# Rescheduling the dense projection work, the quantised-row staging, the V evacuation and the odd-pair attention beats in a fused layernorm, attention and int8 FFN block kernel

A Trainium2 kernel in raw Bass for eight cores, reviewed for correctness before it was run.

## The reference

~~~python
import numpy as np
import jax
import jax.numpy as jnp
def _softmax(x, axis=-1):
    return jax.nn.softmax(x, axis=axis)
def _gelu(x):
    return jax.nn.gelu(x, approximate=True)
def _silu(x):
    return jax.nn.silu(x)
def _sigmoid(x):
    return jax.nn.sigmoid(x)
def _layernorm(x, axis=-1, eps=1e-5):
    m = jnp.mean(x, axis=axis, keepdims=True)
    v = jnp.var(x, axis=axis, keepdims=True)
    return (x - m) / jnp.sqrt(v + eps)
def _scatter_add(tgt, idx, src, axis=0):
    return tgt.at[idx].add(src)
def _segment_sum(src, seg, n):
    return jax.ops.segment_sum(src, seg, n)
kernel_name = 'mk_prb_d1_jaxref_1024_5dbbf7'
def setup_inputs(seed: int = 0):
    np.random.seed(seed)
    _w = jnp.asarray
    def _L0_attn_setup():
        import jax, jax.numpy as jnp
        import numpy as np
        B, S, E = (4, 2048, 1024)
        H = 16
        D = E // H
        WIN = 512
        def _sliding_window_attention(q, k, v, win):
            b, h, s, d = q.shape
            nb = s // win
            scale = 1.0 / jnp.sqrt(jnp.float32(d))
            qb = q.reshape(b, h, nb, win, d)
            kb = k.reshape(b, h, nb, win, d)
            vb = v.reshape(b, h, nb, win, d)
            zpad = jnp.zeros_like(kb[:, :, :1])
            k2 = jnp.concatenate([jnp.concatenate([zpad, kb[:, :, :-1]], axis=2), kb], axis=3)
            v2 = jnp.concatenate([jnp.concatenate([zpad, vb[:, :, :-1]], axis=2), vb], axis=3)
            scores = jnp.einsum('bhnqd,bhnkd->bhnqk', qb, k2) * scale
            qi = jnp.arange(win)[:, None]
            kj = jnp.arange(2 * win)[None, :]
            delta = qi - kj + win
            valid = (delta >= 0) & (delta <= win)
            blk = jnp.arange(nb)[:, None, None]
            valid = valid[None] & (blk * win + (kj[None] - win) >= 0)
            slopes = jnp.exp2(-(jnp.arange(H, dtype=jnp.float32) + 1.0) * 8.0 / H)
            bias = slopes[:, None, None] * delta.astype(jnp.float32)
            scores = jnp.where(valid[None, :, :, :, :][:, None].squeeze(0)[None] if False else valid[None, None], scores + bias[None, :, None], -jnp.inf)
            p = jax.nn.softmax(scores, axis=-1)
            out = jnp.einsum('bhnqk,bhnkd->bhnqd', p, v2)
            return out.reshape(b, h, s, d)
        key = jax.random.key(seed)
        k1, k2, k3 = jax.random.split(key, 3)
        x = jax.random.normal(k1, (B, S, E), dtype=jnp.float32)
        w_in = jax.random.normal(k2, (3 * E, E), dtype=jnp.float32) * 0.02
        w_out = jax.random.normal(k3, (E, E), dtype=jnp.float32) * 0.02
        return {'x': x, 'w_in': w_in, 'w_out': w_out}
    _L0_attn_in = _L0_attn_setup()
    def _L0_ffn_setup():
        import jax, jax.numpy as jnp
        import numpy as np
        B, S, IN, OUT = (4, 8192, 1024, 1024)
        EPS = 1e-06
        def _xla_quantized_matmul(x2d, weight_q, weight_scale):
            amax = jnp.max(jnp.abs(x2d), axis=-1, keepdims=True)
            x_scale = jnp.maximum(amax, EPS) / 127.0
            x_q = jnp.clip(jnp.round(x2d / x_scale), -128, 127).astype(jnp.int8)
            acc = jax.lax.dot_general(x_q, weight_q, (((1,), (1,)), ((), ())), preferred_element_type=jnp.int32)
            return acc.astype(jnp.float32) * x_scale * weight_scale[None, :]
        key = jax.random.key(seed)
        k1, k2, k3, k4 = jax.random.split(key, 4)
        x = jax.random.normal(k1, (B, S, IN), dtype=jnp.float32)
        weight_q = jax.random.randint(k2, (OUT, IN), -128, 128, dtype=jnp.int32).astype(jnp.int8)
        weight_scale = jax.random.uniform(k3, (OUT,), dtype=jnp.float32, minval=0.001, maxval=0.01)
        bias = jax.random.normal(k4, (OUT,), dtype=jnp.float32) * 0.01
        return {'x': x, 'weight_q': weight_q, 'weight_scale': weight_scale, 'bias': bias}
    _L0_ffn_in = _L0_ffn_setup()
    _d = {
        "L0_attn_x": _L0_attn_in["x"],
        "L0_attn_w_in": _L0_attn_in["w_in"],
        "L0_attn_w_out": _L0_attn_in["w_out"],
        "L0_ffn_weight_q": _L0_ffn_in["weight_q"],
        "L0_ffn_weight_scale": _L0_ffn_in["weight_scale"],
        "L0_ffn_bias": _L0_ffn_in["bias"],
    }
    _x0 = _d["L0_attn_x"]
    _d["L0_attn_x"] = jax.random.normal(jax.random.fold_in(jax.random.key(seed), 1), (32, 2048, 1024), dtype=_x0.dtype)
    del _x0
    return _d
def reference(L0_attn_x, L0_attn_w_in, L0_attn_w_out, L0_ffn_weight_q, L0_ffn_weight_scale, L0_ffn_bias):
    def _L0_attn_ref(x, w_in, w_out):
        import jax, jax.numpy as jnp
        import numpy as np
        B, S, E = (4, 2048, 1024)
        H = 16
        D = E // H
        WIN = 512
        def _sliding_window_attention(q, k, v, win):
            b, h, s, d = q.shape
            nb = s // win
            scale = 1.0 / jnp.sqrt(jnp.float32(d))
            qb = q.reshape(b, h, nb, win, d)
            kb = k.reshape(b, h, nb, win, d)
            vb = v.reshape(b, h, nb, win, d)
            zpad = jnp.zeros_like(kb[:, :, :1])
            k2 = jnp.concatenate([jnp.concatenate([zpad, kb[:, :, :-1]], axis=2), kb], axis=3)
            v2 = jnp.concatenate([jnp.concatenate([zpad, vb[:, :, :-1]], axis=2), vb], axis=3)
            scores = jnp.einsum('bhnqd,bhnkd->bhnqk', qb, k2) * scale
            qi = jnp.arange(win)[:, None]
            kj = jnp.arange(2 * win)[None, :]
            delta = qi - kj + win
            valid = (delta >= 0) & (delta <= win)
            blk = jnp.arange(nb)[:, None, None]
            valid = valid[None] & (blk * win + (kj[None] - win) >= 0)
            slopes = jnp.exp2(-(jnp.arange(H, dtype=jnp.float32) + 1.0) * 8.0 / H)
            bias = slopes[:, None, None] * delta.astype(jnp.float32)
            scores = jnp.where(valid[None, :, :, :, :][:, None].squeeze(0)[None] if False else valid[None, None], scores + bias[None, :, None], -jnp.inf)
            p = jax.nn.softmax(scores, axis=-1)
            out = jnp.einsum('bhnqk,bhnkd->bhnqd', p, v2)
            return out.reshape(b, h, s, d)
        b, s, e = x.shape
        qkv = jnp.einsum('bse,fe->bsf', x, w_in)
        q, k, v = jnp.split(qkv, 3, axis=-1)
        def heads(t):
            return t.reshape(b, s, H, D).transpose(0, 2, 1, 3)
        o = _sliding_window_attention(heads(q), heads(k), heads(v), WIN)
        o = o.transpose(0, 2, 1, 3).reshape(b, s, e)
        return jnp.einsum('bse,fe->bsf', o, w_out)
    def _L0_ffn_ref(x, weight_q, weight_scale, bias):
        import jax, jax.numpy as jnp
        import numpy as np
        B, S, IN, OUT = (4, 8192, 1024, 1024)
        EPS = 1e-06
        def _xla_quantized_matmul(x2d, weight_q, weight_scale):
            amax = jnp.max(jnp.abs(x2d), axis=-1, keepdims=True)
            x_scale = jnp.maximum(amax, EPS) / 127.0
            x_q = jnp.clip(jnp.round(x2d / x_scale), -128, 127).astype(jnp.int8)
            acc = jax.lax.dot_general(x_q, weight_q, (((1,), (1,)), ((), ())), preferred_element_type=jnp.int32)
            return acc.astype(jnp.float32) * x_scale * weight_scale[None, :]
        orig_shape = x.shape
        x2d = x.reshape(-1, orig_shape[-1])
        out = _xla_quantized_matmul(x2d, weight_q, weight_scale)
        out = out.reshape(*orig_shape[:-1], out.shape[-1])
        out = out + bias
        return out
    x = L0_attn_x
    xn = _layernorm(x, axis=-1)
    x = x + _L0_attn_ref(xn, L0_attn_w_in, L0_attn_w_out) + _L0_ffn_ref(xn, L0_ffn_weight_q, L0_ffn_weight_scale, L0_ffn_bias)
    return x
~~~

## The kernel before

This version passed the check below.

Parts that the change does not touch are left out, as marked.

~~~python
import numpy as np
import ml_dtypes
import concourse.bass as bass
import concourse.mybir as mybir
from concourse.bass_utils import run_bass_kernel_spmd
from contextlib import ExitStack
F32 = mybir.dt.float32
BF16 = mybir.dt.bfloat16
I8 = mybir.dt.int8
U32 = mybir.dt.uint32
ALU = mybir.AluOpType
AF = mybir.ActivationFunctionType
AX = mybir.AxisListType.X
BF = ml_dtypes.bfloat16
H = 16
E = 1024
TOK = 512
NCORES = 8
SEQ = 2048
SLOPES = [2.0 ** (-(h + 1) * 8.0 / H) for h in range(H)]
MAGIC = 12582912.0
SCALE = 0.125
NE = 7
CENTER = 32.0
NPB = 5
PAIR2 = 3
NXR = 3
ENGS = ("sync", "tensor", "vector", "scalar", "gpsimd")
SEM_OF = {"tensor": "T", "vector": "V", "scalar": "S", "gpsimd": "G"}
TILES = [4, 0, 1, 2, 3]
STEPS = 5
SLOTS = 8
PER_BLOCK = STEPS * SLOTS
PLAN = [
    [("V", 0, 1), ("V", 0, 2), ("V", 0, 3), ("K", 2, 0), ("Q", 2, 0)],
    [("V", 1, 0), ("F", 0, 0), ("P", 0, 0), ("K", 3, 0), ("Q", 3, 0)],
    [("V", 1, 1), ("F", 0, 1), ("P", 0, 1), ("K", 4, 0), ("Q", 4, 0)],
    [("V", 1, 2), ("F", 1, 0), ("P", 1, 0), ("K", 5, 0), ("Q", 5, 0)],
    [("V", 1, 3), ("F", 1, 1), ("P", 1, 1), ("K", 6, 0), ("Q", 6, 0)],
    [("F", 2, 0), ("F", 2, 1), ("P", 2, 0), ("K", 7, 0), ("Q", 7, 0)],
    [("P", 2, 1), ("F", 3, 0), ("P", 3, 0), ("F", 3, 1), ("P", 3, 1)],
    [("K+", 0, 0), ("Q+", 0, 0), ("K+", 1, 0), ("Q+", 1, 0), ("V+", 0, 0)],
]
XN_LOAD = {(0, 0): 0, (1, 0): 1, (2, 0): 2, (3, 0): 3}
XN_STAT = {(1, 1): 0, (2, 1): 1, (3, 1): 2, (4, 1): 3}
XN_NORM = {(1, 2): 0, (2, 2): 1, (3, 2): 2, (4, 2): 3}
XN_AMAX = {(1, 4): 0, (2, 4): 1, (3, 4): 2, (4, 4): 3}
XN_TURN = {(6, 0): 0, (6, 1): 1, (6, 2): 2, (6, 3): 3}
XN_TURN_DMA = (5, 4)
XN_SCALES = (5, 0)
XR_LOAD_OWN = {(5, 0): 0, (7, 0): 1, (7, 3): 2}
XQ_MAKE_OWN = {(7, 1): 0}
XQ_TURN_OWN = {(7, 3): 0}
XR_LOAD = {(3, 0): 3}
XQ_MAKE = {(0, 2): 1, (1, 3): 2, (3, 2): 3}
XB_MAKE = {(0, 1): 0, (2, 3): 1, (4, 3): 2, (5, 2): 3}
XQ_TURN = {(0, 4): 1, (2, 3): 2, (4, 3): 3}
FROWS_AT = (2, 0)
LAST_SLOT = [("FO", 0, 0), ("FO", 0, 1), ("FO", 1, 0), ("FO", 1, 1), ("FO", 2, 0)]
END_PLAN = {(0, 0): ("F", 2, 1), (0, 2): ("F", 3, 0), (0, 3): ("F", 3, 1), (0, 4): ("P", 0, 0),
            (1, 0): ("P", 0, 1), (1, 1): ("P", 1, 0), (1, 2): ("P", 1, 1), (1, 3): ("P", 2, 0),
            (1, 4): ("P", 2, 1), (2, 0): ("P", 3, 0), (2, 1): ("P", 3, 1)}
LAST_LOAD = {(0, 1): 0, (0, 2): 1, (5, 0): 2, (6, 3): 3}
LAST_MAKE = {(4, 4): 0, (5, 3): 1, (6, 4): 2, (7, 2): 3}
LAST_TURN = {(5, 2): 0, (6, 3): 1, (7, 2): 2, (7, 4): 3}
LAST_BIAS = {(5, 2): 0, (6, 1): 1, (7, 1): 2}
END_BIAS = (0, 0)
FIRST_STAT = {(1, 0): 0, (1, 1): 1, (1, 2): 2, (1, 3): 3}
FIRST_AMAX = {(2, 0): 0, (2, 1): 1, (2, 2): 2, (2, 3): 3}
def _split3(x):
    out = []
    rest = np.asarray(x, np.float64)
    for _ in range(3):
        part = rest.astype(np.float32).astype(BF)
        out.append(part)
        rest = rest - part.astype(np.float64)
    return out
def _host_constants():
    c = {}
    c["ident"] = np.eye(128, dtype=BF)
    jj = np.arange(128)[None, :]
    pp = np.arange(128)[:, None]
    tri = np.zeros((128, 256), BF)
    tri[:, 0:128] = np.where(jj > pp, 0.0, 1.0).astype(BF)
    tri[:, 128:256] = np.where(jj < pp, 0.0, 1.0).astype(BF)
    c["tri"] = tri
    pos = np.arange(512, dtype=np.float64)
    er = np.zeros((2, NE, 2, PAIR2, 512), BF)
    for h in range(2 * PAIR2):
        s8 = 8.0 * SLOPES[h]
        keys = _split3(-s8 * (pos + CENTER + 256.0))
        for slot in range(2):
            sign = 1.0 if slot == 0 else -1.0
            off = _split3(np.full(512, sign * s8 * 256.0))
            rows = [np.full(512, s8).astype(BF)] + keys + off
            for r in range(NE):
                er[h % 2, r, slot, h // 2] = rows[r]
    c["erows"] = er.reshape(2, NE, 2 * PAIR2 * 512)
    kb = np.zeros((128, H - 2 * PAIR2, 8), np.float32)
    for h in range(2 * PAIR2, H):
        for chunk in range(8):
            kb[:, h - 2 * PAIR2, chunk] = SLOPES[h] * (256.0 - 128 * chunk - np.arange(128))
    c["kbias"] = kb.reshape(128, (H - 2 * PAIR2) * 8)
    one = np.ones(512, BF)
    q = pos.astype(np.float32).astype(BF)
    fr = np.zeros((3, NE, 2, 512), BF)
    for v, (qrow, sign) in enumerate([(np.zeros(512, BF), 1.0), (q, -1.0), (q, 1.0)]):
        rows = [qrow] + [one] * 3 + [(one * BF(sign)).astype(BF)] * 3
        for r in range(NE):
            fr[v, r, :] = rows[r][None, :]
    c["frows"] = fr.reshape(3, NE, 1024)
    return c
class Prog:
    def __init__(self, sem_names):
        self.ops = {e: [] for e in ENGS}
        self.cnt = {s: 0 for s in sem_names}
    def op(self, eng, fn, waits=(), inc=True):
        sem = SEM_OF[eng] if inc else None
        self.ops[eng].append((fn, list(waits), sem, 1))
        if sem is None:
            return None
        self.cnt[sem] += 1
        return (sem, self.cnt[sem])
    def dma(self, eng, dst, src, sem, waits=()):
        self.ops[eng].append((lambda e, d=dst, s=src: e.dma_start(out=d, in_=s), list(waits), sem, 16))
        self.cnt[sem] += 16
        return (sem, self.cnt[sem])
    def turn(self, dst, src, sem, waits=()):
        self.ops["sync"].append((lambda e, d=dst, s=src: e.dma_start_transpose(d, s), list(waits), sem, 16))
        self.cnt[sem] += 16
        return (sem, self.cnt[sem])
# ... lines 132 to 147 left out
def build_nc(n_seq=4, n_blk=4):
    nc = bass.Bass("TRN2", target_bir_lowering=False)
    NT = n_seq * n_blk
    def dram(name, shape, dt, kind="ExternalInput"):
        return nc.dram_tensor(name, shape, dt, kind=kind).ap()
# ... lines 153 to 161 left out
    trih = dram("tri", [128, 256], BF16)
    erowh = dram("erows", [2, NE, 2 * PAIR2 * 512], BF16)
    kbiash = dram("kbias", [128, (H - 2 * PAIR2) * 8], F32)
    frowh = dram("frows", [3, NE, 1024], BF16)
    w2bf = dram("w2bf", [16, 128, 1024], BF16, "Internal")
    with ExitStack() as ctx:
        def sb(name, shape, dt):
            return ctx.enter_context(nc.sbuf_tensor(name, shape, dt))
# ... lines 170 to 179 left out
        xres = [sb(f"xres{i}", [128, 1024], F32) for i in range(3)]
        xqt = sb("xqt", [128, 512], F32)
        xq = sb("xq", [128, 1024], BF16)
        xqfm = [sb(f"xqfm{i}", [128, 1024], BF16) for i in range(2)]
        xnfm = sb("xnfm", [128, 8 * 512], BF16)
        qa = sb("qa", [128, 4 * 512], BF16)
        qb = sb("qb", [128, 4 * 512], BF16)
        ka = sb("ka", [128, 2 * PAIR2 * 512], BF16)
        kb = sb("kb", [128, 2 * PAIR2 * 512], BF16)
        k2 = sb("k2", [128, 2 * (8 - PAIR2) * 512], BF16)
        q2 = sb("q2", [128, 2 * 512], BF16)
        kbias_sb = sb("kbias_sb", [128, (H - 2 * PAIR2) * 8], F32)
        vst = sb("vst", [128, 2 * 4 * 8 * 192], BF16)
        pbuf = [sb(f"p{i}", [128, 1024], BF16) for i in range(NPB)]
        ofm = [sb(f"ofm{i}", [128, 8 * 512], BF16) for i in range(2)]
        rbuf = sb("r", [128, 512], F32)
        ubuf = [sb(f"u{i}", [128, 512], F32) for i in range(4)]
        small = sb("small", [128, 122], F32)
        small_at = 0
        def cut(n, w):
            nonlocal small_at
            o = small_at
            small_at += n * w
            return [small[:, o + i * w:o + (i + 1) * w] for i in range(n)]
        stbn = cut(4, 12)
        mv = cut(4, 2)
        veps = cut(4, 1)
        negm = cut(3, 4)
        rstd = cut(3, 4)
        amx = cut(2, 4)
        xs = cut(3, 4)
        rxs = cut(1, 4)[0]
        alpha = cut(3, 4)
        mhalf = cut(1, 1)[0]
        def ps(name, cols):
            return ctx.enter_context(nc.psum_tensor(name, [128, cols], F32))
        sc = [ps(f"sc{i}", 1024) for i in range(2)]
        oa = ps("oa", 512)
        ob = ps("ob", 512)
        dn = [ps(f"dn{i}", 512) for i in range(2)]
        dma_sems = (["TN", "TQ0", "TQ1", "C", "CK", "CI", "CW", "CB", "XS2", "XS3", "WV0", "WV1", "WO", "WQ", "EA", "EB", "FA", "FB"]
                    + [f"W{i}" for i in range(4)] + [f"WG{i}" for i in range(4)] + [f"WS{i}" for i in range(4)]
                    + [f"XP{i}" for i in range(2)] + [f"XR{i}" for i in range(NXR)]
                    + [f"ST{i}" for i in range(8)])
        sem_names = ["T", "V", "S", "G"] + dma_sems
        sems = {s: ctx.enter_context(nc.semaphore(s)) for s in sem_names}
        P = Prog(sem_names)
        def kslot(h, slot, c0, w):
            t = ka if h % 2 == 0 else kb
            o = (slot * PAIR2 + h // 2) * 512 + c0
            return t[:, o:o + w]
        def k2slot(p, slot):
            o = (slot * (8 - PAIR2) + p - PAIR2) * 512
            return k2[:, o:o + 512]
        def q2tile(p):
            return q2[:, 512 * (p % 2):512 * (p % 2) + 512]
        def qtile(h, buf, c0, w):
            t = qa if h % 2 == 0 else qb
            return t[:, buf * 512 + c0:buf * 512 + c0 + w]
        def vlhs(h, slot, tc):
            o = ((slot * 4 + tc) * 8 + h // 2) * 192
            return vst[:, o:o + 128] if h % 2 == 0 else vst[:, o + 64:o + 192]
        def vdst(slot, tc, half):
            o = ((slot * 4 + tc) * 8 + half * 4) * 192
            v = vst[:, o:o + 768].rearrange("p (a c) -> p a c", a=4)
            first = v[:, :, 0:64]
            second = v[:, :, 128:192]
            return first, second
        def rows_of(t, tc):
            r = t * TOK + tc * 128
            return slice(r, r + 128)
        dn_free = [[], []]
        dn_next = 0
        sc_free = [[], []]
        o_free = []
        p_free = [[] for _ in range(NPB)]
        r_free = []
        u_free = [[] for _ in range(8)]
        wqk_free = [[] for _ in range(4)]
        wqk_ready = {}
        w2bf_done = {}
        k_done = {}
        q_done = {}
        v_done = {}
        k_seen = {}
        q_seen = {}
        v_seen = {}
        f_ready = {}
        ofm_done = {}
        ofm_free = [[], []]
        xnfm_ready = {}
        xnfm_free = []
        xpre_ready = {}
        xpre_free = [[], []]
        xn_ready = {}
        xn_free = [[] for _ in range(4)]
        xres_ready = {}
        xres_free = [[] for _ in range(NXR)]
        xb_ready = {}
        xq_ready = {}
        xq_free = []
        xqt_free = []
        xqfm_ready = {}
        xqfm_free = [[], []]
        stats = {}
        u_ready = {}
        sc_done = {}
        exp_done = {}
        mask_done = {}
        pv_plan = {}
        den_plan = {}
        norm_plan = {}
        after = []
        last_adds = []
        def xsrc(t, tc):
            return xpre[tc % 2] if t > 0 or tc < 2 else xres[tc - 2]
        ci_tok = P.dma("sync", ident_sb[:, :], identh, "CI")
        for tc in range(4):
            xpre_ready[(0, tc)] = P.dma("sync", xsrc(0, tc)[:, :], xh[rows_of(0, tc), :],
                                        f"XP{tc}" if tc < 2 else f"XS{tc}")
        z = []
        for t_, r0, r1 in [(ka, 64, 128), (kb, 0, 64)]:
            z.append(P.op("scalar", lambda e, a=t_, r0=r0, r1=r1: e.memzero(a[r0:r1, :])))
        for t_, r0, r1 in [(qa, 64, 128), (qb, 0, 64)]:
            z.append(P.op("scalar", lambda e, a=t_, r0=r0, r1=r1: e.memzero(a[r0:r1, :])))
        e_tok = [P.dma("sync", ka[64:64 + NE, :], erowh[0], "EA", waits=[z[0]]),
                 P.dma("sync", kb[0:NE, :], erowh[1], "EB", waits=[z[1]])]
        def load_frows(buf, variant, waits):
            a = P.dma("sync", qa[64:64 + NE, buf * 512:buf * 512 + 1024], frowh[variant], "FA", waits=waits)
            b = P.dma("sync", qb[0:NE, buf * 512:buf * 512 + 1024], frowh[variant], "FB")
            return [a, b]
        f_odd = load_frows(2, 2, [z[2], z[3]])
# ... lines 312 to 321 left out
        QK = [(k, p) for p in range(8) for k in ("K", "Q")]
# ... lines 323 to 348 left out
        def set_ones():
            vones = vst[:, :].rearrange("p (a c) -> p a c", c=192)[:, :, 64:128]
            ones_tok.append(P.op("gpsimd", lambda e: e.memset(vones, 1.0)))
        def load_late_weights():
# ... lines 353 to 392 left out
        def xn_amax(t, tc):
            i, g = tc % 4, t % 3
            x = xsrc(t, tc)
            tok = P.op("vector", lambda e: e.tensor_reduce(
                out=amx[t % 2][:, tc:tc + 1], in_=x[:, :], axis=AX, op=ALU.max,
                apply_absolute_value=True), waits=[stats[("d", t, tc)]])
            if t == 0 and tc >= 2:
                xres_free[tc - 2][:] = [tok, xn_ready[(t, tc)]]
            else:
                xpre_free[tc % 2][:] = [tok, xn_ready[(t, tc)]]
            stats[("amx", t, tc)] = tok
        def xn_scales(t):
# ... lines 405 to 414 left out
            stats[("alpha", t)] = v
        def turn(src, ready):
            nonlocal dn_next
            b = dn_next % 2
            dn_next += 1
            bank = dn[b][:, :].bitcast(BF16)
            tok = None
            for ec in range(8):
                tok = P.op("tensor", lambda e, ec=ec: e.transpose(
                    bank[:, 128 * ec:128 * (ec + 1)], src[:, 128 * ec:128 * (ec + 1)], ident_sb[:, :]),
                    waits=(ready + [ci_tok] + dn_free[b]) if ec == 0 else (), inc=(ec == 7))
            return b, bank, tok
# ... lines 427 to 433 left out
        def xn_turn(t, tc):
            b, bank, tok = turn(xn[tc], [xn_ready[(t, tc)]])
            xn_free[tc] = [tok]
            def evac():
                dst = xnfm[:, :].rearrange("p (a b) -> p a b", b=512)[:, :, 128 * tc:128 * (tc + 1)]
                s = P.op("scalar", lambda e: e.copy(out=dst, in_=bank.rearrange("p (a b) -> p a b", a=8)),
                         waits=[tok] + xnfm_free)
                dn_free[b] = [s]
                xnfm_ready[t] = s
            after.append(evac)
        def xres_of(t, tc):
            if t == NT - 1 and tc < 2:
                return xpre[tc], xpre_free[tc], f"XP{tc}"
            i = (4 * t + (tc - 2 if t == NT - 1 else tc)) % NXR
# ... lines 448 to 464 left out
                    op0=ALU.mult, op1=ALU.add), waits=[v] + xq_free)
                xqt_free[:] = [v]
            xq_ready[(t, tc)] = v
            stats[("taken", t, tc)] = a
        def xq_bias(t, tc):
            buf = xres_of(t, tc)[0]
            for q in range(4):
                cols = slice(256 * q, 256 * q + 256)
                xb_ready[(t, tc)] = P.op("gpsimd", lambda e, cols=cols: e.tensor_tensor(
                    out=buf[:, cols], in0=buf[:, cols], in1=biasb_sb[:, cols], op=ALU.add),
                    waits=[late_c["biasb"], stats[("taken", t, tc)]])
        def xq_turn(t, tc):
            dst = xqfm[tc % 2][:, :].rearrange("p (a b) -> p a b", a=8)
            tok = P.turn(dst, xq[:, :], f"TQ{tc % 2}", [xq_ready[(t, tc)]] + xqfm_free[tc % 2])
            xq_free[:] = [tok]
            xqfm_ready[(t, tc)] = tok
        def group(n, lhs, rhs, waits):
            nonlocal dn_next
            b = dn_next % 2
            dn_next += 1
            tok = None
            for k in range(n):
                tok = P.op("tensor", lambda e, k=k: e.matmul(
                    out=dn[b][:, :], lhsT=lhs(k), rhs=rhs(k), start=(k == 0), stop=(k == n - 1)),
                    waits=(waits + dn_free[b]) if k == 0 else (), inc=(k == n - 1))
            return b, tok
        def group_kq(kind, t, p):
            seq = 16 * t + QK.index((kind, p))
            i = seq % 4
            b, tok = group(8, lambda k: wqk[i][:, 128 * k:128 * (k + 1)],
                           lambda k: xnfm[:, 512 * k:512 * (k + 1)],
                           [wqk_ready[seq], xnfm_ready[t]])
            wqk_free[i] = [tok]
            xnfm_free[:] = [tok]
            load_wqk(seq + 4)
            def evac():
                if p >= PAIR2:
                    if kind == "K":
                        dst, old = k2slot(p, t % 2), k_seen.get((t % 2, p), [])
                    else:
                        dst, old = q2tile(p), q_seen.get(("q2", p % 2), [])
                    v = P.op("vector", lambda e: e.tensor_copy(out=dst, in_=dn[b][:, :]), waits=[tok] + old)
                    dn_free[b] = [v]
                    (k_done if kind == "K" else q_done)[(t, p)] = [v]
                    return
                if kind == "K":
                    o = ((t % 2) * PAIR2 + p) * 512
                    da, db = ka[0:64, o:o + 512], kb[64:128, o:o + 512]
                    old = k_seen.get((t % 2, p), [])
                else:
                    buf = 2 * (t % 2) + p % 2
                    da, db = qa[0:64, buf * 512:buf * 512 + 512], qb[64:128, buf * 512:buf * 512 + 512]
                    old = q_seen.get(buf, [])
                s = P.op("scalar", lambda e: e.copy(out=da, in_=dn[b][0:64, :]), waits=[tok] + old)
                v = P.op("vector", lambda e: e.tensor_copy(out=db, in_=dn[b][64:128, :]), waits=[tok] + old)
                dn_free[b] = [s, v]
                (k_done if kind == "K" else q_done)[(t, p)] = [s, v]
            after.append(evac)
        def group_v(t, half, tc):
            b, tok = group(8, lambda k: xnfm[:, 512 * k + 128 * tc:512 * k + 128 * (tc + 1)],
                           lambda k: wv_sb[:, 4096 * half + 512 * k:4096 * half + 512 * (k + 1)],
                           [wv_tok[half], xnfm_ready[t]])
            xnfm_free[:] = [tok]
            def evac():
                first, second = vdst(t % 2, tc, half)
                src = dn[b][:, :].rearrange("p (a h d) -> p a h d", a=4, h=2)
                old = v_seen.get((t % 2, half), [])
                s = P.op("scalar", lambda e: e.copy(out=first, in_=src[:, :, 0, :]), waits=[tok] + old)
                s2 = P.op("scalar", lambda e: e.copy(out=second, in_=src[:, :, 1, :]))
                dn_free[b] = [s2]
                v_done[(t, half)] = s2
            after.append(evac)
        def u_of(t, tc, half):
            i = 2 * tc + half
            if t == NT - 1 and tc >= 2:
                return i, xn[i - 4][:, :].bitcast(F32)
            return i % 4, ubuf[i % 4][:, :]
        def group_f(t, tc, half):
            b, tok = group(8, lambda k: xqfm[tc % 2][:, 128 * k:128 * (k + 1)],
                           lambda k: wq_sb[:, 1024 * k + 512 * half:1024 * k + 512 * (half + 1)],
                           [xqfm_ready[(t, tc)], late_w["wq"]])
            xqfm_free[tc % 2] = [tok]
            ui, u = u_of(t, tc, half)
            g = t % 3
            cols = slice(512 * half, 512 * half + 512)
            def evac():
                v = P.op("vector", lambda e: e.scalar_tensor_tensor(
                    out=u[:, :], in0=dn[b][:, :], scalar=xs[g][:, tc:tc + 1],
                    in1=wsb_sb[:, cols], op0=ALU.mult, op1=ALU.mult),
                    waits=(xn_free[ui - 4] if ui >= 4 else []) + [tok, late_c["wsb"]] + u_free[ui])
                dn_free[b] = [v]
                u_ready[(t, tc, half)] = v
                if t == NT - 1:
                    last_adds.append((t, tc, half))
            after.append(evac)
        def add_rows(t, tc, half, ready):
            _, u = u_of(t, tc, half)
            buf, free, _ = xres_of(t, tc)
            for q in range(2):
                a = P.op("gpsimd", lambda e, q=q: e.tensor_tensor(
                    out=u[:, 256 * q:256 * q + 256], in0=u[:, 256 * q:256 * q + 256],
                    in1=buf[:, 512 * half + 256 * q:512 * half + 256 * q + 256], op=ALU.add),
                    waits=[ready, xb_ready[(t, tc)]])
            free[:] = [a]
            return a
        def group_p(t, tc, half):
            of = ofm[t % 2]
            b, tok = group(8, lambda k: of[:, 512 * k + 128 * tc:512 * k + 128 * (tc + 1)],
                           lambda k: wout_sb[:, 1024 * k + 512 * half:1024 * k + 512 * (half + 1)],
                           [ofm_done[(t, 7)], late_w["wout"]])
            ofm_free[t % 2] = [tok]
            ui, u = u_of(t, tc, half)
            cols = slice(512 * half, 512 * half + 512)
            def evac():
                v = P.op("vector", lambda e: e.tensor_tensor(
                    out=u[:, :], in0=dn[b][:, :], in1=u[:, :], op=ALU.add),
                    waits=[tok, u_ready[(t, tc, half)]])
                dn_free[b] = [v]
                a = v if t == NT - 1 else add_rows(t, tc, half, v)
                st = P.dma("sync", outh[rows_of(t, tc), 512 * half:512 * half + 512], u[:, :],
                           f"ST{ui}", waits=[a])
                u_free[ui] = [st]
            after.append(evac)
        def dense(t, item):
            kind, a, c = item
            if kind in ("K", "Q", "V"):
                if 0 <= t < NT:
                    group_v(t, a, c) if kind == "V" else group_kq(kind, t, a)
            elif kind in ("K+", "Q+", "V+"):
                if t + 1 < NT:
                    group_v(t + 1, a, c) if kind == "V+" else group_kq(kind[0], t + 1, a)
            elif kind == "FO":
                group_f(t, a, c)
            elif 1 <= t:
                group_f(t - 1, a, c) if kind == "F" else group_p(t - 1, a, c)
        def parts(t, j):
            first = t % n_blk == 0
            if j == 4:
                return [(4, 0, 512)]
            if j == 3:
                return [] if first else [(3, 0, 512)]
            cut = 128 * (j + 1)
            return ([] if first else [(j, 0, cut)]) + [(j + 5, cut, 512)]
        def key_of(t, c):
            return (t % 2, c - 4) if c >= 4 else ((t - 1) % 2, c)
        def scores(b, t, p, j):
# ... lines 611 to 616 left out
            for hp in range(2):
                h = 2 * p + hp
                for (c, c0, c1) in todo:
                    slot, tc = key_of(t, c)
                    last = hp == 1 and c == todo[-1][0]
                    tok = P.op("tensor", lambda e, h=h, slot=slot, tc=tc, c0=c0, c1=c1, hp=hp: e.matmul(
                        out=sc[b % 2][:, 512 * hp + c0:512 * hp + c1],
# ... lines 624 to 630 left out
        def scores2(b, t, p, j):
# ... lines 632 to 638 left out
            for (c, c0, c1) in todo:
                slot, tc = key_of(t, c)
                for hp in range(2):
                    r = slice(64 * hp, 64 * hp + 64)
                    tok = P.op("tensor", lambda e, r=r, slot=slot, tc=tc, c0=c0, c1=c1, hp=hp: e.matmul(
                        out=sc[b % 2][:, 512 * hp + c0:512 * hp + c1],
                        lhsT=k2slot(p, slot)[r, 128 * tc:128 * tc + 128], rhs=q2tile(p)[r, c0:c1],
                        start=True, stop=True, tile_position=(64 * hp, 0)),
                        waits=waits, inc=(hp == 1 and c == todo[-1][0]))
                    waits = ()
            sc_done[b] = tok
# ... lines 650 to 652 left out
        def exps2(b, t, p, j):
            todo = parts(t, j)
            waits = [sc_done.get(b), kb_tok] + p_free[b % NPB]
            for (c, c0, c1) in todo:
                for hp in range(2):
                    o = (2 * (p - PAIR2) + hp) * 8 + c
                    tok = P.op("scalar", lambda e, c0=c0, c1=c1, hp=hp, o=o: e.activation(
                        out=pbuf[b % NPB][:, 512 * hp + c0:512 * hp + c1],
                        in_=sc[b % 2][:, 512 * hp + c0:512 * hp + c1], func=AF.Exp,
                        bias=kbias_sb[:, o:o + 1], scale=SCALE),
                        waits=waits, inc=(hp == 1 and c == todo[-1][0]))
                    waits = ()
            if todo:
# ... lines 666 to 677 left out
        def mask(b, t, j):
            todo = parts(t, j)
            if not todo:
                return
            first = t % n_blk == 0
            if j == 4:
                c0, m0, w = 0, 128, 128
            elif j == 3:
                c0, m0, w = 384, 0, 128
            elif first:
                c0, m0, w = 128 * (j + 1), 128, 128
            else:
# ... lines 690 to 694 left out
        def pv(bp, t, p, j, last):
# ... lines 696 to 700 left out
            for hp in range(2):
                h = 2 * p + hp
                bank = oa if hp == 0 else ob
                for n, (c, c0, c1) in enumerate(todo):
                    slot, tc = key_of(t, c)
                    end = n == len(todo) - 1
                    tok = P.op("tensor", lambda e, h=h, slot=slot, tc=tc, c0=c0, c1=c1, hp=hp, bank=bank,
                               end=end: e.matmul(
                        out=bank[:, c0:c1], lhsT=vlhs(h, slot, tc),
                        rhs=pbuf[bp % NPB][:, 512 * hp + c0:512 * hp + c1],
                        start=(j == TILES[0]), stop=(last and end)),
                        waits=waits, inc=(hp == 1 and end))
                    waits = ()
            p_free[bp % NPB] = [tok]
            for slot in range(2):
                v_seen[(slot, p // 4)] = [tok]
            return tok
        def den(t, p, tok):
            r = rbuf
            P.op("scalar", lambda e: e.activation(out=r[0:64, :], in_=oa[64:128, :], func=AF.Ln),
                 waits=[tok] + r_free, inc=False)
            s = P.op("scalar", lambda e: e.activation(out=r[64:128, :], in_=ob[0:64, :], func=AF.Ln))
            return P.op("scalar", lambda e: e.activation(out=r[:, :], in_=r[:, :], func=AF.Exp, scale=-1.0),
                        waits=[s])
        def norm(t, p, tok):
            r = rbuf
            dst = ofm[t % 2]
            old = ofm_free[t % 2] if p == 0 else []
            P.op("vector", lambda e: e.tensor_tensor(
                out=dst[0:64, 512 * p:512 * (p + 1)], in0=oa[0:64, :], in1=r[0:64, :], op=ALU.mult),
                waits=[tok] + old, inc=False)
            v = P.op("vector", lambda e: e.tensor_tensor(
                out=dst[64:128, 512 * p:512 * (p + 1)], in0=ob[64:128, :], in1=r[64:128, :], op=ALU.mult))
            o_free[:] = [v]
            r_free[:] = [v]
            ofm_done[(t, p)] = v
        last_mask = None
        for t in range(-1, NT + 1):
            for slot in range(SLOTS):
                for i in range(STEPS):
                    b = PER_BLOCK * (t + 1) + STEPS * slot + i
                    at = (slot, i)
                    own = 0 <= t < NT
                    j = TILES[i]
                    halves = own and slot >= PAIR2
                    if own and not halves:
                        scores(b, t, slot, j)
                    first2 = slot == PAIR2 and i == 0
                    if halves and (b % 2 == 0 or first2):
                        for n in range(b, b + 2 - b % 2):
                            scores2(n, t, (n % PER_BLOCK) // STEPS, TILES[n % STEPS])
                    if halves and b % 2 == 1:
                        exps2(b, t, slot, j)
                    todo, after[:] = list(after), []
                    for f in todo:
                        f()
                    if b in norm_plan:
                        norm(*norm_plan.pop(b))
                    if last_mask is not None:
                        mask(*last_mask)
                        last_mask = None
                    if b in den_plan:
                        tp, pp, tok = den_plan.pop(b)
                        norm_plan[b + 1] = (tp, pp, den(tp, pp, tok))
                    if own:
                        if not halves:
                            exps(b, t, j)
                        elif b % 2 == 0:
                            exps2(b, t, slot, j)
                        last_mask = (b, t, j)
                        n_tiles = [k for k in TILES if parts(t, k)]
                        if j in n_tiles:
                            beat = b - i + {0: 4, 1: 4, 2: 5, 3: 5, 4: 6}[i]
                            pv_plan.setdefault(beat, []).append((b, t, slot, j, j == n_tiles[-1]))
                    if t == NT:
                        if at in END_PLAN:
                            dense(t, END_PLAN[at])
                    else:
                        dense(t, LAST_SLOT[i] if t == NT - 1 and slot == 7 else PLAN[slot][i])
                    if 0 < t + 1 < NT and at == XN_TURN_DMA:
                        xn_turn_dma(t + 1)
                    if t + 1 == 0 and at in XN_TURN:
                        xn_turn(t + 1, XN_TURN[at])
                    load_at, make_at, turn_at = (
                        (LAST_LOAD, LAST_MAKE, LAST_TURN) if t == NT - 1
                        else (XR_LOAD_OWN, XQ_MAKE_OWN, XQ_TURN_OWN))
                    if own and at in turn_at:
                        xq_turn(t, turn_at[at])
                    if 0 <= t - 1 < NT - 1 and at in XQ_TURN:
                        xq_turn(t - 1, XQ_TURN[at])
                    for (bp, tp, pp, jp, lastp) in pv_plan.pop(b, []):
                        tok = pv(bp, tp, pp, jp, lastp)
                        if lastp:
                            base = bp - TILES.index(jp)
                            den_plan[base + 7] = (tp, pp, tok)
                    if t + 1 < NT:
                        if at in XN_LOAD:
                            xn_load(t + 1, XN_LOAD[at])
                        stat_at, norm_at, amax_at = (
                            (XN_STAT, XN_NORM, XN_AMAX) if t >= 0 else (FIRST_STAT, FIRST_STAT, FIRST_AMAX))
                        if at in stat_at:
                            xn_stat(t + 1, stat_at[at])
                        if at in norm_at:
                            xn_norm(t + 1, norm_at[at])
                        if at in amax_at:
                            xn_amax(t + 1, amax_at[at])
                        if at == XN_SCALES:
                            xn_scales(t + 1)
                    if own and at in load_at:
                        xr_load(t, load_at[at])
                    if own and at in make_at:
                        xq_make(t, make_at[at])
                    if 0 <= t - 1 < NT - 1:
                        if at in XR_LOAD:
                            xr_load(t - 1, XR_LOAD[at])
                        if at in XQ_MAKE:
                            xq_make(t - 1, XQ_MAKE[at])
                        if at in XB_MAKE:
                            xq_bias(t - 1, XB_MAKE[at])
                    for item in [k for k in last_adds if (k[0], k[1]) in xb_ready]:
                        last_adds.remove(item)
                        u_ready[item] = add_rows(*item, u_ready[item])
                    if t == NT - 1 and at in LAST_BIAS:
                        xq_bias(t, LAST_BIAS[at])
                    if t == NT and at == END_BIAS:
                        xq_bias(t - 1, 3)
                    if t == -1 and at == (1, 1):
                        load_wv0()
                    if t == -1 and at == (3, 0):
                        set_ones()
                    if t == 0 and at == (2, 0):
                        load_late_constants()
                    if t == -1 and at == (7, 0):
                        load_late_weights()
                    if t == 0 and at == (4, 0):
                        load_late_weights2()
                    if own and at == FROWS_AT and t % 2 == 1 and t + 1 < NT:
                        fr = load_frows(0, 0 if (t + 1) % n_blk == 0 else 1, q_seen[0] + q_seen[1])
                        f_ready[0] = f_ready[1] = fr
        for f in after:
            f()
        P.ops["sync"].append((lambda e: e.nop(), [(s, P.cnt[s]) for s in dma_sems if P.cnt[s]], None, 1))
        block = ctx.enter_context(nc.Block())
        P.emit(block, sems)
    return nc
def _shard_inputs(L0_attn_x, L0_attn_w_in, L0_attn_w_out, L0_ffn_weight_q,
                  L0_ffn_weight_scale, L0_ffn_bias, n_seq=4, n_cores=NCORES):
    x = np.ascontiguousarray(np.asarray(L0_attn_x, np.float32))
    w_in = np.asarray(L0_attn_w_in, np.float32)
    w_out = np.asarray(L0_attn_w_out, np.float32)
    wq = np.asarray(L0_ffn_weight_q, np.int8)
    ws = np.asarray(L0_ffn_weight_scale, np.float32)
    bi = np.asarray(L0_ffn_bias, np.float32)
    w_inT = np.ascontiguousarray(w_in.T)
    w2 = np.ascontiguousarray(
        w_inT.reshape(8, 128, 24, 128).transpose(2, 1, 0, 3)[0:16].reshape(16, 128, 1024))
    wv = np.ascontiguousarray(
        w_inT[:, 2048:3072].reshape(8, 128, 2, 512).transpose(2, 1, 0, 3).reshape(2, 128, 4096))
    wout = np.ascontiguousarray(w_out.T.reshape(8, 128, 1024).transpose(1, 0, 2).reshape(128, 8192))
# ... lines 860 to 879 left out
~~~

## The change

The new `PLAN` finishes all V groups by slot 2, so the second half of V is ready well before the later head pairs need it, and spreads the previous block's F and P groups over slots 1 to 6. `XQ_MAKE` and `XQ_TURN` move to follow the new F positions. Each V group is now evacuated by one ScalarE copy through a four-dimensional destination instead of two copies. For odd head pairs in the two-bank path, the last PV tile and the denominator run one step earlier, because their exponentials are already issued at that point.

~~~diff
--- before.py
+++ after.py
@@ -29,15 +29,17 @@
 SEM_OF = {"tensor": "T", "vector": "V", "scalar": "S", "gpsimd": "G"}
 TILES = [4, 0, 1, 2, 3]
 STEPS = 5
 SLOTS = 8
+PV_BEAT = {0: 4, 1: 4, 2: 5, 3: 5, 4: 6}
+PV_BEAT_ODD = {0: 4, 1: 4, 2: 5, 3: 5, 4: 5}
 PER_BLOCK = STEPS * SLOTS
 PLAN = [
     [("V", 0, 1), ("V", 0, 2), ("V", 0, 3), ("K", 2, 0), ("Q", 2, 0)],
-    [("V", 1, 0), ("F", 0, 0), ("P", 0, 0), ("K", 3, 0), ("Q", 3, 0)],
-    [("V", 1, 1), ("F", 0, 1), ("P", 0, 1), ("K", 4, 0), ("Q", 4, 0)],
-    [("V", 1, 2), ("F", 1, 0), ("P", 1, 0), ("K", 5, 0), ("Q", 5, 0)],
-    [("V", 1, 3), ("F", 1, 1), ("P", 1, 1), ("K", 6, 0), ("Q", 6, 0)],
+    [("V", 1, 0), ("F", 0, 0), ("V", 1, 1), ("K", 3, 0), ("Q", 3, 0)],
+    [("V", 1, 2), ("P", 0, 0), ("V", 1, 3), ("K", 4, 0), ("Q", 4, 0)],
+    [("F", 0, 1), ("P", 0, 1), ("F", 1, 0), ("K", 5, 0), ("Q", 5, 0)],
+    [("P", 1, 0), ("F", 1, 1), ("P", 1, 1), ("K", 6, 0), ("Q", 6, 0)],
     [("F", 2, 0), ("F", 2, 1), ("P", 2, 0), ("K", 7, 0), ("Q", 7, 0)],
     [("P", 2, 1), ("F", 3, 0), ("P", 3, 0), ("F", 3, 1), ("P", 3, 1)],
     [("K+", 0, 0), ("Q+", 0, 0), ("K+", 1, 0), ("Q+", 1, 0), ("V+", 0, 0)],
 ]
@@ -51,11 +53,11 @@
 XR_LOAD_OWN = {(5, 0): 0, (7, 0): 1, (7, 3): 2}
 XQ_MAKE_OWN = {(7, 1): 0}
 XQ_TURN_OWN = {(7, 3): 0}
 XR_LOAD = {(3, 0): 3}
-XQ_MAKE = {(0, 2): 1, (1, 3): 2, (3, 2): 3}
+XQ_MAKE = {(0, 2): 1, (1, 3): 2, (4, 0): 3}
 XB_MAKE = {(0, 1): 0, (2, 3): 1, (4, 3): 2, (5, 2): 3}
-XQ_TURN = {(0, 4): 1, (2, 3): 2, (4, 3): 3}
+XQ_TURN = {(0, 4): 1, (3, 2): 2, (5, 0): 3}
 FROWS_AT = (2, 0)
 LAST_SLOT = [("FO", 0, 0), ("FO", 0, 1), ("FO", 1, 0), ("FO", 1, 1), ("FO", 2, 0)]
 END_PLAN = {(0, 0): ("F", 2, 1), (0, 2): ("F", 3, 0), (0, 3): ("F", 3, 1), (0, 4): ("P", 0, 0),
             (1, 0): ("P", 0, 1), (1, 1): ("P", 1, 0), (1, 2): ("P", 1, 1), (1, 3): ("P", 2, 0),
@@ -240,12 +242,10 @@
             o = ((slot * 4 + tc) * 8 + h // 2) * 192
             return vst[:, o:o + 128] if h % 2 == 0 else vst[:, o + 64:o + 192]
         def vdst(slot, tc, half):
             o = ((slot * 4 + tc) * 8 + half * 4) * 192
-            v = vst[:, o:o + 768].rearrange("p (a c) -> p a c", a=4)
-            first = v[:, :, 0:64]
-            second = v[:, :, 128:192]
-            return first, second
+            v = vst[:, o:o + 768].rearrange("p (a h d) -> p a h d", a=4, h=3)
+            return v[:, :, 0:3:2, :]
         def rows_of(t, tc):
             r = t * TOK + tc * 128
             return slice(r, r + 128)
         dn_free = [[], []]
@@ -525,13 +525,12 @@
                            lambda k: wv_sb[:, 4096 * half + 512 * k:4096 * half + 512 * (k + 1)],
                            [wv_tok[half], xnfm_ready[t]])
             xnfm_free[:] = [tok]
             def evac():
-                first, second = vdst(t % 2, tc, half)
-                src = dn[b][:, :].rearrange("p (a h d) -> p a h d", a=4, h=2)
                 old = v_seen.get((t % 2, half), [])
-                s = P.op("scalar", lambda e: e.copy(out=first, in_=src[:, :, 0, :]), waits=[tok] + old)
-                s2 = P.op("scalar", lambda e: e.copy(out=second, in_=src[:, :, 1, :]))
+                s2 = P.op("scalar", lambda e: e.copy(
+                    out=vdst(t % 2, tc, half), in_=dn[b][:, :].rearrange("p (a h d) -> p a h d", a=4, h=2)),
+                    waits=[tok] + old)
                 dn_free[b] = [s2]
                 v_done[(t, half)] = s2
             after.append(evac)
         def u_of(t, tc, half):
@@ -769,9 +768,9 @@
                             exps2(b, t, slot, j)
                         last_mask = (b, t, j)
                         n_tiles = [k for k in TILES if parts(t, k)]
                         if j in n_tiles:
-                            beat = b - i + {0: 4, 1: 4, 2: 5, 3: 5, 4: 6}[i]
+                            beat = b - i + (PV_BEAT_ODD if halves and slot % 2 else PV_BEAT)[i]
                             pv_plan.setdefault(beat, []).append((b, t, slot, j, j == n_tiles[-1]))
                     if t == NT:
                         if at in END_PLAN:
                             dense(t, END_PLAN[at])
@@ -791,9 +790,9 @@
                     for (bp, tp, pp, jp, lastp) in pv_plan.pop(b, []):
                         tok = pv(bp, tp, pp, jp, lastp)
                         if lastp:
                             base = bp - TILES.index(jp)
-                            den_plan[base + 7] = (tp, pp, tok)
+                            den_plan[base + (6 if pp >= PAIR2 and pp % 2 else 7)] = (tp, pp, tok)
                     if t + 1 < NT:
                         if at in XN_LOAD:
                             xn_load(t + 1, XN_LOAD[at])
                         stat_at, norm_at, amax_at = (
~~~

## The check

The check is the build for the chip, then a run in the instruction-level simulator with its race detector on. The run must end, and the outputs must be finite and agree with the reference within bounds. The ways it can end:

A. it passes
B. a data race: two accesses to the same memory (SBUF, PSUM or DRAM) that nothing orders, a PSUM bank conflict among them
C. a semaphore race: a wait that different increments can meet, or an increment or clear that is not ordered with a wait and can change what the wait sees
D. deadlock or hang: instructions wait on each other for ever, whether the build finds the cycle, the simulator stops, or the run times out
E. NaN or inf turns up in an output or on the way
F. wrong values: finite, but they differ from the reference by more than the check allows
G. a read of memory that was never written or still holds another tile's data, or an access out of bounds
H. the build refuses the kernel: no space, an operand or instruction that the hardware rules do not allow, or a check of the builder such as low-precision accumulation
I. the chip stops the program with an error

## The review, before the run

`Prog` records waits as the tokens that exist when a call is traced. Every wait therefore names an earlier op, and trace order is a valid execution order. That rules out a deadlock. The danger is a moved consumer whose token is not yet in a free list when the next writer copies that list.

**Checked and found safe**
- **`xqfm`:** F(0,1) is at (3,0) and the turn of tc 2 at (3,2). F(1,1) is at (4,1) and the turn of tc 3 at (5,0). Both turns pick up the new `xqfm_free`, and F(2,0) and F(3,0) follow their turns.
- **`ubuf`:** each F precedes its P, and reuse waits on `u_free[ui]`.
- **`dn`:** groups still alternate banks, and each evacuation is traced one step after its group.
- **V copy:** `v[:, :, 0:3:2, :]` has shape [128, 4, 2, 64] with free steps 192, 128 and 1. It covers columns 0..63 and 128..191 of each 192, matches the source shape, and leaves the ones columns alone.
- **`PV_BEAT_ODD`:** the base of an odd slot is odd, so tile i=4 has odd b and `exps2` is traced at b. Its mask is traced at base+5, before `pv` in that step. `den` at base+6 and `norm` at base+7 precede the next pair's first `pv` at base+9.
- **`ofm_done[(t-1, 7)]`:** it is set at (0,2) of the next block, and the first P is at (2,1).
- **`xb_ready`:** each entry exists before its `add_rows`.

**`xres`: the place that deserves the least trust**

`xres_of` picks `(4*t + tc) % NXR` with `NXR = 3` in any block but the last, so tc 0 and tc 3 of such a block share a buffer. For t=0 both are `xres[0]`.

`XR_LOAD = {(3, 0): 3}` did not move. At (3,0) the load for tc 3 can wait only on what `xres_free` holds then.

Before the change, P(0,1) was at (2,2) and its evacuation, including `add_rows`, was traced at (2,3). The load at (3,0) therefore waited for the last residual read.

Now P(0,0) is at (2,1) with its adds at (2,2), and P(0,1) is at (3,1) with its adds at (3,2). The load at (3,0) sees only the P(0,0) token from `free[:] = [a]`. The GpSimd adds at (3,2) then read `buf[:, 512 * half + 256 * q:...]` with half=1, columns 512..1023 of the same buffer. Those adds wait on `[ready, xb_ready[(t, tc)]]`: the VectorE result and the old bias add.

Neither side waits on the other. The DMA write and the GpSimd read are unordered from block t=1 on, in every block that has a predecessor. If the load lands first, the output also gets tc 3's residual, without bias, in tc 0's rows.

The body of `xr_load` is not shown. Even so, no token for the later adds exists when it is traced, and the adds carry no wait on the load.

**`xq`: a second break in the last block**

`xq` is a single buffer. For t = NT-1, `XQ_MAKE` now writes (NT-2, 3) at (4,0) and `XQ_TURN` reads it at (5,0). The unchanged `LAST_MAKE = {(4, 4): 0, ...}` writes `xq` for (NT-1, 0) in between. Its `xq_free` holds only the turn of tc 2 from (3,2).

The turn at (5,0) waits for the older VectorE count, so the transpose read and the new write are also unordered. The old turn at (4,3) came just before (4,4).

The Trainium skill's page "DMA: Bandwidth & Descriptors" says a completed semaphore is what shows that a transfer's data has landed. Queue position on `sync` does not protect either buffer from another engine.

**Chances**

The simulator may also produce wrong numbers, but the race detector should report the `xres` pair at block 1 first. The build should accept the new access pattern.

A 3%, B 90%, C 1%, D 1%, E 0.5%, F 3%, G 0.5%, H 1%, I 0%.

Forecast: B

## The result

The version failed with a data race.

~~~text
RaceCondition: Single-core race (core 0)
READ(xres0) without proper synchronization with prior op WRITE(xres0) that updates XR0 to 32, but this READ only waited on XR0 >= 16. The prior op is SDMA packets on HWDGE queue of SP (qSPDynamicHW) engines 0,1,2,3,4,5,6,7,8,9,10,11,12,13,14,15 (#65 on engine 0).
Prior Instruction I-174 :  SP DMACopy out=[dt.float32@xres0_set:[[1024, 128], [1, 1024]]] in=[dt.float32@x_set+393216:[[1024, 128], [1, 1024]]] queue=qSPDynamicHW mode=Copy oob_is_err=True cce_op=AluOpType.bypass single_packet=False ant_dge_precooked=True  update:S[XR0]+=16
Current Instruction I-18782 :  PL TensorTensor out=[dt.float32@u1_set:[[512, 128], [1, 256]]] in=[dt.float32@u1_set:[[512, 128], [1, 256]], dt.float32@xres0_set+512:[[1024, 128], [1, 256]]] op=AluOpType.add  update:S[G]++1
~~~

## The repair

A later version passed the same check. Against the failing version:

~~~diff
--- before.py
+++ after.py
@@ -47,22 +47,22 @@
 XN_STAT = {(1, 1): 0, (2, 1): 1, (3, 1): 2, (4, 1): 3}
 XN_NORM = {(1, 2): 0, (2, 2): 1, (3, 2): 2, (4, 2): 3}
 XN_AMAX = {(1, 4): 0, (2, 4): 1, (3, 4): 2, (4, 4): 3}
 XN_TURN = {(6, 0): 0, (6, 1): 1, (6, 2): 2, (6, 3): 3}
 XN_TURN_DMA = (5, 4)
 XN_SCALES = (5, 0)
 XR_LOAD_OWN = {(5, 0): 0, (7, 0): 1, (7, 3): 2}
 XQ_MAKE_OWN = {(7, 1): 0}
 XQ_TURN_OWN = {(7, 3): 0}
-XR_LOAD = {(3, 0): 3}
-XQ_MAKE = {(0, 2): 1, (1, 3): 2, (4, 0): 3}
+XR_LOAD = {(3, 3): 3}
+XQ_MAKE = {(0, 2): 1, (1, 3): 2, (4, 2): 3}
 XB_MAKE = {(0, 1): 0, (2, 3): 1, (4, 3): 2, (5, 2): 3}
-XQ_TURN = {(0, 4): 1, (3, 2): 2, (5, 0): 3}
+XQ_TURN = {(0, 4): 1, (3, 2): 2, (4, 4): 3}
 FROWS_AT = (2, 0)
 LAST_SLOT = [("FO", 0, 0), ("FO", 0, 1), ("FO", 1, 0), ("FO", 1, 1), ("FO", 2, 0)]
 END_PLAN = {(0, 0): ("F", 2, 1), (0, 2): ("F", 3, 0), (0, 3): ("F", 3, 1), (0, 4): ("P", 0, 0),
             (1, 0): ("P", 0, 1), (1, 1): ("P", 1, 0), (1, 2): ("P", 1, 1), (1, 3): ("P", 2, 0),
             (1, 4): ("P", 2, 1), (2, 0): ("P", 3, 0), (2, 1): ("P", 3, 1)}
 LAST_LOAD = {(0, 1): 0, (0, 2): 1, (5, 0): 2, (6, 3): 3}
 LAST_MAKE = {(4, 4): 0, (5, 3): 1, (6, 4): 2, (7, 2): 3}
 LAST_TURN = {(5, 2): 0, (6, 3): 1, (7, 2): 2, (7, 4): 3}
 LAST_BIAS = {(5, 2): 0, (6, 1): 1, (7, 1): 2}
~~~

## Why

**What broke.** The change moved the last read of a residual buffer but left the refill of that buffer where it was. `xres_of` picks a buffer with `(4 * t + (tc - 2 if t == NT - 1 else tc)) % NXR`. With `NXR = 3`, tc 0 and tc 3 of any block but the last share a buffer, and for block 0 that is `xres0`.

**The order before.** P(0,1) stood at (2,2). Its evacuation ran from `after` at (2,3), where `add_rows` set `free[:] = [a]`. The load for tc 3, from `XR_LOAD = {(3, 0): 3}`, was traced later and could wait on that token.

**The order in the failing version.**
- P(0,0) is at (2,1), and its adds are traced at (2,2).
- The load for tc 3 is traced at (3,0). The newest token it can hold is from the adds of half 0.
- P(0,1) is at (3,1), and its adds are traced at (3,2). They wait on `[ready, xb_ready[(t, tc)]]`, and neither token follows the new load.

The write and the later read are therefore ordered in neither direction.

**The message, counted out.** The DMA source offset is 393216 = 384 × 1024, and row 384 is block 0, tc 3. The semaphore value 32 is the second load on XR0; the first was tc 0 of block 0, traced at (5,0).

The reading add takes `xres0_set+512` for 256 columns, which is half 1, q = 0. It writes `u1_set`. The index 2·tc + half, modulo 4, gives 1 for tc 0 or tc 2 with half 1. The wait of only 16 on XR0 leaves tc 0 of block 0. This is `add_rows(0, 0, 1, ...)`, traced in loop trip t=1 at (3,2).

If the load lands first, columns 512..1023 of tc 0's output rows receive the input rows of tc 3.

**What the repair does.** `XR_LOAD = {(3, 3): 3}` removes the reported race. The adds of P(0,1) are traced at (3,2) and put their token in the free list, so the load at (3,3) finds it. The load then really waits for the last read, so this is a cure and does not merely quiet the detector. The later version passed.

`XQ_TURN` for tc 3 going from (5,0) to (4,4) closes a second opening that the message does not name. In the last block, `LAST_MAKE` writes `xq` at (4,4). With the turn at (5,0), that write was traced before the read of tc 3's rows and could only wait for the turn of tc 2. At (4,4) the turn is traced before the make in the same step, so `xq_free[:] = [tok]` is ready in time.

`XQ_MAKE` going from (4,0) to (4,2) is not needed for either ordering. (4,0) already came after the load at (3,3) and after the turn at (3,2).

The new `vdst`, the single V copy, `PV_BEAT_ODD` and the changed `den_plan` step are untouched by the repair and passed with it.

**Not settled.** The run stopped at `xres0`, so the `xq` opening rests on reading the code alone. No run of the three repair lines one by one is shown. Moving only `XR_LOAD` should clear the reported message but leave `xq` open (not run).

## On a chip

It could do harm on a chip. Nothing makes the DMA write and the GpSimd read wait for each other, so if the load lands first, wrong residual rows are added without an error. This rests on the code and on the Trainium skill's page "Trainium Architecture — The Big Picture", which says engines synchronise only through semaphores and that unsynchronised access to one memory is a real hazard; no chip run is shown.

## The review in hindsight

The review named the fault and the right letter. The deciding step was to place the unmoved load between the two halves of the same row tile: "The load at (3,0) sees only the P(0,0) token from `free[:] = [a]`." It then checked the other direction, that the adds at (3,2) carry no wait on the load. It did not need the hidden body of `xr_load`, because no token for those adds existed yet.

Its prediction that the `xres` pair of block 1 would be reported first also held.

The `xq` finding agrees with the repair's move of the turn to (4,4), but no run reported it. It calls the pending count an "older VectorE count". The engine of that last `xq` write stands in lines left out; it is GpSimd, so the name is wrong, and the argument holds without it.

## What to carry to other kernels

When a schedule table moves a consumer, list every producer that refills the same physical buffer and check that each is still traced after the buffer's last read. Work out the sharing with the real modulus: three buffers for four tiles put tiles 0 and 3 in one place. Where waits are copied from a free list at trace time, a reader traced later than the refill gives it nothing to wait on. Check the special tables of the first and last block as well, since they may write the same buffer at steps that did not move.
